# Graph aggregation layer with residual, layer norms and top-one expert routing

A Trainium2 kernel in raw Bass, and a series of changes to it. Each change is traced through the code, then its result is given.

SP stores layer-normalised rows in `xn_dram`, and Pool gathers them per edge by indirect DMA into the three sections of `xring`. DVE builds weighted one-hot matrices, PE multiplies the gathered rows with them, and DVE adds the results from PSUM into `agg`, a ring of NS = 8 slots of SLOT = 640 columns. DVE's main loop runs 129 steps, 104 gathers and 25 groups of 512 nodes, and reads each step's kind and indices, and a group step's columns, from `steps_i`. A group step takes the finished sums, and PE, DVE and ACT compute the messages, normalisation, hidden layer and gate logits and extend the per-expert lists; afterwards node tiles are gathered by expert, multiplied with `wd` and scattered to `out`. Counting semaphores order the engines, and `Ticker` orders dependent DVE instructions.

## The inputs

The reference program's inputs, by name, type and shape:

~~~text
x: float32 [12500, 256]
src: int32 [212500]
dst: int32 [212500]
edge_weight: float32 [212500]
L0_gnn_W: float32 [256, 256]
L0_gnn_b: float32 [256]
L0_ffn_W1: float32 [256, 1024]
L0_ffn_b1: float32 [1024]
L0_ffn_Wg: float32 [1024, 8]
L0_ffn_bg: float32 [8]
L0_ffn_Wd: float32 [8, 1024, 256]
L0_ffn_bd: float32 [8, 256]
~~~

## The kernel

This version passes the check below. Parts that the changes do not touch are left out, as marked.

~~~python
from contextlib import ExitStack
import concourse.bass as bass
from concourse import mybir
F32 = mybir.dt.float32
I32 = mybir.dt.int32
ALU = mybir.AluOpType
ACT = mybir.ActivationFunctionType
AX = mybir.AxisListType
DVE = mybir.EngineType.DVE
PE = mybir.EngineType.PE
P = 128
N = 12500
C = 256
KC = C // P
HID = 1024
HC = HID // P
E = 8
EPS = 1e-5
GROUP = 512
QB = GROUP // P
NF = -(-N // GROUP)
NODES = NF * GROUP
NB = NODES // P
EDGES = 212500
STEP_TILES = 16
NG = -(-EDGES // (P * STEP_TILES))
SECTIONS = 3
OCT = 8
OCTS = STEP_TILES // OCT
SPAN = 80
LANES = 32
HALF_LANES = LANES // 2
TILES = NG * STEP_TILES
TABLE = TILES + STEP_TILES
STEPS = NG + NF
SLOT = GROUP + P
NS = 1 << (2 + -(-STEP_TILES * P // GROUP) - 1).bit_length()
ACC0 = STEP_TILES
MM0 = SECTIONS * STEP_TILES
GATE_COLS = LANES
ROW = C + HID + E
LOGITS = C + HID
LN_ROWS = 10
LN_CHUNKS = NB // LN_ROWS
NT = (N + E * (P - 1)) // P
RING2 = 4
ROUNDS = NT // RING2
REACH = GROUP // P + 1
LIST_COLS = E * REACH
LIST_WIDTH = -(-N // P) + REACH + 1
IOTA = max(P, STEPS, NB, NT)
PAD_ROW = N + (-N) % 64
RSQRT_MAGIC = float(0x5F3759DF)
RSQRT_LINKS = 13
FFN_LINKS = 8 + RSQRT_LINKS
LIST_LINKS = 15
class Ticker:
    def __init__(self, eng, sem, base, between=None):
        self.eng, self.sem, self.base, self.n, self.between = eng, sem, base, 0, between
    def __call__(self, ins):
        self.n += 1
        ins.then_inc(self.sem, 1)
        if self.between:
            self.between()
        self.eng.wait_ge(self.sem, self.base + self.n)
def build(nc, x, srcT, dstT, wT, gnn_WT, gnn_b, W1, b1T, Wg, bg, Wd, bd, out):
    assert PAD_ROW + P <= NODES and NB % LN_ROWS == 0
    ctx = ExitStack()
    with ctx:
        def sb(name, shape, dt=F32):
            return ctx.enter_context(nc.sbuf_tensor(name, shape, dt))
        def psum(name, shape=(P, 512), dt=F32):
            return ctx.enter_context(nc.psum_tensor(name, list(shape), dt))
        def sem(name):
            return ctx.enter_context(nc.semaphore(name))
        xn_dram = nc.dram_tensor("xn_table", (NODES, C), F32, kind="Internal").ap()
        row_dram = nc.dram_tensor("row_table", (NODES, ROW), F32, kind="Internal").ap()
        big = sb("big", [P, NB * C])
        ln_rows = big[:, :].rearrange("p (r c) -> p r c", c=C)
        xring = big[:, 0:SECTIONS * STEP_TILES * C].rearrange("p (t c) -> p t c", c=C)
        agg0 = SECTIONS * STEP_TILES * C
        agg = big[:, agg0:agg0 + KC * NS * SLOT].rearrange("p (k n) -> p k n", k=KC)
        wd = big[:, 0:E * HC * C].rearrange("p (a c) -> p a c", c=C)
        after_wd = E * HC * C
        bd_bc = big[:, after_wd:after_wd + E * C]
        after_wd = max(after_wd + E * C, agg0 + KC * NS * SLOT)
        slot_at = after_wd + 2 * QB * C + GROUP
        assert slot_at + QB * P <= NB * C
        xg, xn2 = (big[:, after_wd + a * QB * C:after_wd + (a + 1) * QB * C].rearrange("p (q c) -> p q c", c=C)
                   for a in range(2))
        gate_parts = big[:, after_wd + 2 * QB * C:slot_at]
        slot_oh = big[:, slot_at:slot_at + QB * P].rearrange("p (q n) -> p q n", n=P)
        src_i = sb("src_i", [P, TABLE], I32)
        w_f = sb("w_f", [P, TABLE])
        rel_f = sb("rel_f", [P, TABLE])
        shift_f = sb("shift_f", [P, TILES // OCT])
        off_i = sb("off_i", [1, TILES], I32)
        octs_i = sb("octs_i", [1, NG, 2 + OCTS], I32)
        steps_i = sb("steps_i", [P, STEPS, 6], I32)
        stage = sb("stage", [P, SECTIONS, STEP_TILES], I32)
        parts = sb("parts", [P, OCTS, C])
        sel = parts[:, :, :].rearrange("p a b -> p (a b)").rearrange("p (s n) -> p s n", n=P)
        place = sb("place", [P, OCTS, SPAN])
        iota2 = sb("iota2", [P, 2, LANES])
        selv = sb("sel_narrow", [P, SECTIONS * STEP_TILES * LANES])
        wt = sb("wt", [P, KC, C])
        w1 = sb("w1", [P, KC, HID])
        b1 = sb("b1", [P, HC])
        wg = sb("wg", [P, HC, GATE_COLS])
        fold = sb("fold", [P, E])
        gnn_b_bc = sb("gnn_b_bc", [P, C])
        bg_bc = sb("bg_bc", [P, E])
        zero_col = sb("zero_col", [P, KC])
        ident = sb("ident", [P, P])
        ones = sb("ones", [P, P])
        upper = sb("upper", [P, P])
        iota_i = sb("iota_i", [P, IOTA], I32)
        iota = sb("iota", [P, IOTA])
        part_i = sb("part_i", [P, 1], I32)
        part = sb("part", [P, 1])
        hidT = sb("hidT", [P, HC, GROUP])
        rows = sb("rows", [P, QB, ROW])
        aggs = sb("aggs", [P, KC, GROUP])
        xn2T = sb("xn2T", [P, KC, GROUP])
        stats = sb("stats", [P, 2 * LN_ROWS, 6])
        meanvar = sb("meanvar", [P, NB, 2])
# ... lines 127 to 187 left out
        s_pass = sem("pool_waits_passed")
        s_pass_dve = sem("dve_waits_passed")
        s_gath = [sem(f"gathered{h}") for h in range(SECTIONS)]
        s_sel = sem("sel_ready")
# ... lines 192 to 249 left out
        psY2 = [psT2[i][0][:, 0:C] for i in range(RING2)]
        def load_values(ap, engine, top):
            return nc.values_load_multi_w_load_instructions(ap, engines=(engine,), min_val=0, max_val=top)[1]
        def step_field(load, k, a, b, engine, top):
            return load(steps_i[0:1, bass.ds(k, 1), a:b].rearrange("a b c -> a (b c)"), engine, top)
        def load_columns(ap, engine, top):
            return nc.values_load_multi_w_load_instructions(
                ap, engines=(engine,), min_val=0, max_val=top,
                skip_runtime_bounds_check_because="columns and kinds are worked out within their bounds")[1]
        block = ctx.enter_context(nc.Block())
        @block.sync
        def _(sp):
# ... lines 262 to 269 left out
            for c in range(LN_CHUNKS):
                sp.wait_ge(s_ln_applied, (c + 1) * LN_ROWS)
                sp.dma_start(xnr[:, c * LN_ROWS:(c + 1) * LN_ROWS, :],
                             ln_rows[:, c * LN_ROWS:(c + 1) * LN_ROWS, :]).then_inc(s_xn_stored, 16)
            sp.dma_start(w_f[:, :], wT[:, :]).then_inc(s_weights, 16)
            sp.dma_start(wt[:, :, :], gnn_WT.rearrange("(k p) o -> p k o", p=P)).then_inc(s_weights, 16)
            sp.dma_start(w1[:, :, :], W1.rearrange("(k p) h -> p k h", p=P)).then_inc(s_weights, 16)
            sp.dma_start(wg[:, :, :], Wg.rearrange("(c p) e -> p c e", p=P)).then_inc(s_weights, 16)
            sp.dma_start(b1[:, :], b1T[:, :]).then_inc(s_weights, 16)
# ... lines 279 to 281 left out
            sp.wait_ge(s_xn_stored, 16 * LN_CHUNKS)
            sp.dma_start(xg[:, :, :], x[0:GROUP, :].rearrange("(q p) c -> p q c", p=P)).then_inc(s_xg, 16)
            def store_x2(f):
                sp.wait_ge(s_xn2, f + 1)
                sp.dma_start(row_dram[bass.ds(f * GROUP, GROUP), 0:C].rearrange("(q p) c -> p q c", p=P),
                             xg[:, :, :]).then_inc(s_x2_st, 16)
                sp.wait_ge(s_x2_st, f * 16 + 16)
            def load_x(f):
                sp.dma_start(xg[:, :, :], x[bass.ds(f * GROUP, GROUP), :]
                             .rearrange("(q p) c -> p q c", p=P)).then_inc(s_xg, 16)
            def store_rows(f):
                sp.wait_ge(s_rows, f + 1)
                sp.dma_start(row_dram[bass.ds(f * GROUP, GROUP), C:ROW].rearrange("(q p) c -> p q c", p=P),
                             rows[:, :, C:ROW]).then_inc(s_rows_st, 16)
                sp.wait_ge(s_rows_st, f * 16 + 16)
                sp.sem_inc(s_rows_free, 1)
# ... lines 298 to 304 left out
            store_rows(NF - 2)
            sp.wait_ge(s_edge_mm, TILES + MM0)
            sp.wait_ge(s_ffn, (NF - 1) * FFN_LINKS + 2)
            for e in range(E):
                sp.dma_start(wd[:, e * HC:(e + 1) * HC, :],
# ... lines 310 to 313 left out
        def _(pool):
            nc.gpsimd.memset(ones[:, :], 1.0).then_inc(s_pool_c, 1)
            nc.gpsimd.iota(iota_i[:, :], [[1, IOTA]], base=0, channel_multiplier=0).then_inc(s_pool_c, 1)
            nc.gpsimd.iota(part_i[:, :], [[0, 1]], base=0, channel_multiplier=1).then_inc(s_pool_c, 1)
            pool.wait_ge(s_pool_c, 3)
            nc.gpsimd.affine_select(out=ident[:, :], in_=ones[:, :], compare_op=ALU.is_equal, fill=0.0,
# ... lines 320 to 324 left out
            def gather_section(g):
                h = g % SECTIONS
                for j in range(STEP_TILES):
                    if j % (STEP_TILES // 2) == 0:
                        pool.wait_ge(s_edge_mm, g * STEP_TILES + STEP_TILES // 2 + j)
                    nc.gpsimd.indirect_dma_start(
                        out=xring[:, h * STEP_TILES + j, :], out_offset=None, in_=xn_dram[:, :],
                        in_offset=bass.IndirectOffsetOnAxis(
                            ap=src_i[:, g * STEP_TILES + j:g * STEP_TILES + j + 1], axis=0)
                    ).then_inc(s_gath[h], 16)
            for g in range(NG):
                gather_section(g)
            def gather_routed(t, i):
                pool.wait_ge(s_r2free, t + 1)
                pool.sem_inc(s_pass, 1)
                nc.gpsimd.tensor_copy(st_in[:, i:i + 1], perm_i[:, bass.ds(t, 1)]).then_inc(s_st2, 1)
                pool.wait_ge(s_st2, t + 1)
                pool.sem_inc(s_pass, 1)
                nc.gpsimd.indirect_dma_start(
                    out=grow[i], out_offset=None, in_=row_dram[:, :],
                    in_offset=bass.IndirectOffsetOnAxis(ap=st_in[:, i:i + 1], axis=0)).then_inc(s_g2[i], 16)
            def scatter_routed(t, i):
                pool.wait_ge(s_o2, t + 1)
                pool.sem_inc(s_pass, 1)
                nc.gpsimd.indirect_dma_start(
                    out=out[:, :], out_offset=bass.IndirectOffsetOnAxis(ap=st_out[:, i:i + 1], axis=0),
                    in_=ybuf[i], in_offset=None, bounds_check=N - 1, oob_is_err=False).then_inc(s_st[i], 16)
            pool.wait_ge(s_perm, 1)
            pool.wait_ge(s_rows_free, NF + 1)
            for i in range(RING2):
                gather_routed(i, i)
# ... lines 356 to 366 left out
        def _(act):
# ... lines 368 to 375 left out
            def copy_xn2T(f):
                for k in range(KC):
                    act.wait_ge(s_xt, f * KC + k + 1)
                    nc.scalar.activation(xn2T[:, k, :], psH[k][:, :], ACT.Identity).then_inc(s_xtc, 1)
            def hidden(f):
                for c in range(HC):
                    act.wait_ge(s_h, f * HC + c + 1)
                    nc.scalar.activation(hidT[:, c, :], psH[c % 2][:, :], ACT.Gelu,
                                         bias=b1[:, c:c + 1]).then_inc(s_gelu, 1)
                act.wait_ge(s_gp, f + 1)
                nc.scalar.activation(gate_parts[:, :], psG[:, :], ACT.Identity).then_inc(s_gc, 1)
# ... lines 387 to 391 left out
            def routed_act(t, i):
# ... lines 393 to 398 left out
                nc.scalar.activation(expv[:, i, :], grow[i][:, LOGITS:ROW], ACT.Exp,
                                     bias=negmax[:, i:i + 1], accum_out=esum[:, i:i + 1]).then_inc(s_e2, 1)
            with act.Fori(0, ROUNDS) as r:
                for i in range(RING2):
                    routed_act(r * RING2 + i, i)
            for t in range(ROUNDS * RING2, NT):
                routed_act(t, t % RING2)
        @block.tensor
        def _(pe):
            pe.sem_inc(s_edge_mm, MM0)
            pe.wait_ge(s_pool_c, 5)
            pe.wait_ge(s_masks, 1)
            nc.tensor.matmul(psG[:, 0:2 * STEPS + 2 * NG], ones[:, :], step_masks,
                             start=True, stop=True).then_inc(s_cnt_mm, 1)
            pe.wait_ge(s_weights, 16 * 7)
            pe.wait_ge(s_tabs, 1)
            def gather_step(g, h):
                pe.wait_ge(s_gath[h], (g + (SECTIONS - h)) * STEP_TILES * 16 // SECTIONS)
                wide, = load_columns(octs_i[0:1, bass.ds(g, 1), 0:1].rearrange("a b c -> a (b c)"), PE, 1)
                with pe.If(wide == 0):
                    pe.wait_ge(s_narrow, g + 1)
                    for o in range(OCTS):
                        for odd in range(2):
                            for j in range(OCT // 2):
                                t = h * STEP_TILES + o * OCT + 2 * j + odd
                                mm = nc.tensor.matmul(psQ[j * LANES:(j + 1) * LANES, o * C:(o + 1) * C],
                                                      sel_narrow[:, t, :], xring[:, t, :],
                                                      start=(odd == 0), stop=(odd == 1))
                    mm.then_inc(s_edge_mm, STEP_TILES)
                    pe.wait_ge(s_parts, g + 1)
                    for o in range(OCTS):
                        for k in range(KC):
                            at = (o * KC + k) * SPAN
                            mm = nc.tensor.matmul(psW[:, at:at + SPAN], parts[:, o, k * P:(k + 1) * P],
                                                  place[:, o, :], start=True, stop=True)
                    mm.then_inc(s_placed, 1)
                with pe.If(wide == 1):
                    for j in range(STEP_TILES):
                        n = g * STEP_TILES + j
                        pe.wait_ge(s_sel, n + 1)
                        pe.wait_ge(s_acc, n + ACC0 - 1)
                        for k in range(KC):
                            mm = nc.tensor.matmul(psE[j % 2][:, k * P:(k + 1) * P],
                                                  xring[:, h * STEP_TILES + j, k * P:(k + 1) * P],
                                                  sel[:, j % 2, :], start=True, stop=True)
                        mm.then_inc(s_edge_mm, 1)
                    pe.sem_inc(s_placed, 1)
            def rank_list(b):
                pe.wait_ge(s_chosen, b + 1)
                oh = chosen[:, :, :].rearrange("p q e -> p (q e)")
                at, total = list_rank, list_total
                nc.tensor.matmul(psE[0][:, at], upper[:, :], oh, start=True, stop=False)
                for d in range(1, QB):
                    nc.tensor.matmul(psE[0][:, at.start + d * E:at.stop], ones[:, :], oh[:, 0:(QB - d) * E],
                                     start=False, stop=(d == QB - 1))
                for q in range(QB):
                    mm = nc.tensor.matmul(psE[0][:, total], ones[:, :], oh[:, q * E:(q + 1) * E],
                                          start=(q == 0), stop=(q == QB - 1))
                mm.then_inc(s_rank, 1)
            def extend_list(b):
                pe.wait_ge(s_rank_oh, b + 1)
                for q in range(QB):
                    mm = nc.tensor.matmul(psE[0][:, list_new], slot_oh[:, q, :], col_oh[:, q, :],
                                          start=(q == 0), stop=(q == QB - 1))
                mm.then_inc(s_list, 1)
            def messages(f):
                pe.wait_ge(s_aggs, f + 1)
                for q in range(QB):
                    for k in range(KC):
                        mm = nc.tensor.matmul(psA[q // 2][:, (q % 2) * C:(q % 2 + 1) * C],
                                              aggs[:, k, q * P:(q + 1) * P], wt[:, k, :],
                                              start=(k == 0), stop=(k == KC - 1))
                mm.then_inc(s_z, 1)
            def transpose_xn2(f):
                pe.wait_ge(s_xn2, f + 1)
                for k in range(KC):
                    for q in range(QB):
                        mm = nc.tensor.transpose(psH[k][:, q * P:(q + 1) * P],
                                                 xn2[:, q, k * P:(k + 1) * P], ident[:, :])
                    mm.then_inc(s_xt, 1)
            def hidden(f, following=None):
                rank_list(f)
                pe.wait_ge(s_xtc, f * KC + KC)
                for c in range(HC):
                    if c == 3 and following is not None:
# ... lines 484 to 530 left out
            def transposes(t3, i):
                pe.wait_ge(s_g2[i], t3 * 16 + 16)
                for k in range(2):
                    for j in range(4):
                        c = 4 * k + j
                        mm = nc.tensor.transpose(psT2[i][k][:, j * P:(j + 1) * P],
                                                 grow[i][:, C + c * P:C + (c + 1) * P], ident[:, :])
                    mm.then_inc(s_t2, 1)
            def product(t, i):
                e8 = pe.value_load(texp_i[0:1, bass.ds(t, 1), 0:1].rearrange("a b c -> a (b c)"),
                                   min_val=0, max_val=(E - 1) * HC)
                pe.wait_ge(s_c2, t * 2 + 2)
                for c in range(HC):
                    mm = nc.tensor.matmul(psY2[i], hT2[i][:, c, :], wd[:, bass.ds(e8 + c, 1), :],
                                          start=(c == 0), stop=(c == HC - 1))
                mm.then_inc(s_y2, 1)
# ... lines 547 to 558 left out
        def _(dve):
            def moments(link, mv, stats):
                n = mv.shape[1]
                diff, squares = nhalf[:, 0:n], newton[:, 0:n]
# ... lines 563 to 568 left out
                link(nc.vector.scalar_tensor_tensor(out=mv[:, :, 1], in0=squares, scalar=1.0 / C, in1=diff,
                                                    op0=ALU.mult, op1=ALU.add))
            def rsqrt(link, y, var):
                n = y.shape[1]
                v, a = nhalf[:, 0:n], newton[:, 0:n]
# ... lines 574 to 582 left out
                def __init__(self):
                    self.row = 0
                def __call__(self):
                    c, j = divmod(self.row, LN_ROWS)
                    if c < LN_CHUNKS and c <= self.last_chunk:
                        if j == 0:
                            dve.wait_ge(s_ln_load[c], 16)
                        nc.vector.bn_stats(stats[:, (c % 2) * LN_ROWS + j, :],
                                           ln_rows[:, self.row, :]).then_inc(s_ln_stat, 1)
                        self.row += 1
# ... lines 593 to 671 left out
            next_i, third = octs_i[0:1, :, 1 + OCTS], span_tile[0:1, :].bitcast(I32)
            tick(nc.vector.tensor_scalar(next_i, iota_i[0:1, 0:NG], 1.0, None, ALU.add))
            tick(nc.vector.tensor_scalar(third, next_i, 171.0, None, ALU.mult))
            tick(nc.vector.tensor_scalar(third, third, 9, None, ALU.logical_shift_right))
            tick(nc.vector.scalar_tensor_tensor(out=next_i, in0=third, scalar=-float(SECTIONS), in1=next_i,
                                                op0=ALU.mult, op1=ALU.add))
            nc.vector.tensor_scalar(next_i, next_i, float(STEP_TILES * LANES), None, ALU.mult)
            nc.vector.tensor_copy(u[2].bitcast(I32), psG[:, 0:STEPS])
            tick(nc.vector.tensor_copy(u[3].bitcast(I32), psG[:, STEPS:2 * STEPS]))
            is_group, groups, gathers, section, prev = (a.bitcast(I32) for a in (u[2], u[3], u[4], u[5], u[0]))
            nc.vector.tensor_scalar(prev, groups, float(NS - 1), None, ALU.add)
            tick(nc.vector.tensor_tensor(gathers, iota_i[:, 0:STEPS], groups, ALU.subtract))
            nc.vector.tensor_scalar(prev, prev, NS - 1, None, ALU.bitwise_and)
            tick(nc.vector.tensor_scalar(section, gathers, 171.0, None, ALU.mult))
            tick(nc.vector.tensor_scalar(section, section, 9, None, ALU.logical_shift_right))
            tick(nc.vector.scalar_tensor_tensor(out=section, in0=section, scalar=-float(SECTIONS), in1=gathers,
                                                op0=ALU.mult, op1=ALU.add))
            is_first, earlier = u[1].bitcast(I32), u[6].bitcast(I32)
            tick(nc.vector.tensor_scalar(is_first, groups, 0.0, None, ALU.is_equal))
            tick(nc.vector.tensor_tensor(is_first, is_first, is_group, ALU.mult))
            tick(nc.vector.scalar_tensor_tensor(out=section, in0=is_group, scalar=float(SECTIONS), in1=section,
                                                op0=ALU.mult, op1=ALU.max))
            nc.vector.tensor_tensor(steps_i[:, :, 0], section, is_first, ALU.add)
            tick(nc.vector.tensor_scalar(earlier, groups, -1.0, 0.0, ALU.add, ALU.max))
            tick(nc.vector.tensor_tensor(earlier, gathers, earlier, ALU.subtract))
            tick(nc.vector.tensor_tensor(earlier, earlier, is_group, ALU.mult))
            nc.vector.tensor_tensor(steps_i[:, :, 1], gathers, earlier, ALU.subtract)
            nc.vector.tensor_copy(steps_i[:, :, 2], gathers)
            slots = is_first
            tick(nc.vector.tensor_scalar(slots, groups, NS - 1, None, ALU.bitwise_and))
            nc.vector.tensor_copy(steps_i[:, :, 3], groups)
            nc.vector.tensor_scalar(steps_i[:, :, 4], slots, float(SLOT), None, ALU.mult)
            tick(nc.vector.tensor_scalar(steps_i[:, :, 5], prev, float(SLOT), float(GROUP), ALU.mult, ALU.add))
            dve.wait_ge(s_weights, 16 * 7)
            def narrow_onehots(g, start):
                n = STEP_TILES // 2
                nc.vector.tensor_tensor(
                    selv[:, bass.ds(start, STEP_TILES * LANES)].rearrange("p (t h n) -> p t h n", h=2, n=LANES),
                    iota2[:, :, :].unsqueeze(1).to_broadcast([P, n, 2, LANES]),
                    rel_f[:, bass.ds(g * STEP_TILES, STEP_TILES)].rearrange("p (t h) -> p t h", h=2)
                    .unsqueeze(3).to_broadcast([P, n, 2, LANES]),
                    ALU.is_equal).then_inc(s_narrow_eq, 1)
            def narrow_weights(g, start):
                both = selv[:, bass.ds(start, STEP_TILES * LANES)].rearrange("p (t n) -> p t n", n=LANES)
                dve.wait_ge(s_narrow_eq, g + 1)
                nc.vector.tensor_tensor(
                    both, both,
                    w_f[:, bass.ds(g * STEP_TILES, STEP_TILES)].unsqueeze(2).to_broadcast([P, STEP_TILES, LANES]),
                    ALU.mult).then_inc(s_narrow, 1)
            narrow_onehots(0, 0)
            narrow_weights(0, 0)
            dve.wait_ge(s_xn_stored, 16 * LN_CHUNKS)
            nc.vector.memset(agg, 0.0).then_inc(s_acc, ACC0)
            nc.vector.memset(lists[:, :, :], 0.0)
            nc.vector.memset(count[:, :], 0.0)
            nc.vector.memset(full_i[:, :], 0)
            nc.vector.memset(chosen[:, :, :], 0.0).then_inc(s_chosen, 1)
            nc.vector.memset(node1[:, 0:QB], 0.0)
            nc.vector.tensor_scalar(column0[:, :], iota[:, 0:E], -float(REACH), None, ALU.mult)
            nc.vector.tensor_scalar(e_rank[:, :], iota[:, 0:E], -1.0, float(E), ALU.mult, ALU.add)
            tick(nc.vector.tensor_scalar(node1[:, QB:], iota[:, 0:NB], float(P), part[:, 0:1], ALU.mult, ALU.add))
            tick(nc.vector.tensor_scalar(valid[:, :], node1[:, QB:], float(N), None, ALU.is_lt))
            tick(nc.vector.scalar_tensor_tensor(out=node1[:, QB:], in0=node1[:, QB:], scalar=1.0, in1=valid[:, :],
                                                op0=ALU.add, op1=ALU.mult))
            dve.wait_ge(s_acc, ACC0)
            nc.vector.memset(stats[:, :, :], 0.0).then_inc(s_tabs, 1)
            def gather_step(g):
                wide, *at, start = load_columns(octs_i[0:1, bass.ds(g, 1), :].rearrange("a b c -> a (b c)"), DVE,
                                        (NS - 1) * SLOT + GROUP - 1)
                start = start.with_bounds(min_val=0, max_val=(SECTIONS - 1) * STEP_TILES * LANES)
                with dve.If(wide == 0):
                    def accumulate(o):
                        dve.wait_ge(s_acc, g * STEP_TILES + o * OCT + ACC0)
                        win = agg[:, :, bass.ds(at[o], SPAN)]
                        nc.vector.tensor_tensor(win, psW[:, o * KC * SPAN:(o + 1) * KC * SPAN]
                                                .rearrange("p (k n) -> p k n", k=KC),
                                                win, ALU.add).then_inc(s_acc, OCT)
                    nc.vector.tensor_tensor(
                        place[:, :, :], iota[:, 0:SPAN].unsqueeze(1).to_broadcast([P, OCTS, SPAN]),
                        shift_f[:, bass.ds(g * OCTS, OCTS)].unsqueeze(2).to_broadcast([P, OCTS, SPAN]),
                        ALU.is_equal)
                    dve.wait_ge(s_edge_mm, g * STEP_TILES + STEP_TILES + MM0)
                    nc.vector.tensor_copy(parts[:, :, :], psQ[:, :].rearrange("p (o c) -> p o c", c=C)).then_inc(s_parts, 1)
                    narrow_onehots(g + 1, start)
                    dve.wait_ge(s_placed, g + 1)
                    for o in range(OCTS):
                        accumulate(o)
                    narrow_weights(g + 1, start)
                    dve.sem_inc(s_sel, STEP_TILES)
                with dve.If(wide == 1):
                    with dve.Fori(0, STEP_TILES // 2) as r:
                        for i in range(2):
                            n = g * STEP_TILES + r * 2 + i
                            nc.vector.tensor_scalar(sel[:, i, :], iota[:, 0:P], rel_f[:, bass.ds(n, 1)],
                                                    w_f[:, bass.ds(n, 1)], ALU.is_equal, ALU.mult).then_inc(s_sel, 1)
                            off, = load_columns(off_i[0:1, bass.ds(n, 1)], DVE, (NS - 1) * SLOT + GROUP - 1)
                            dve.wait_ge(s_edge_mm, n + 1 + MM0)
                            dve.wait_ge(s_acc, n + ACC0)
                            dve.sem_inc(s_pass_dve, 1)
                            win = agg[:, :, bass.ds(off, P)]
                            nc.vector.tensor_tensor(win, psE[i][:, 0:KC * P].rearrange("p (k n) -> p k n", k=KC),
                                                    win, ALU.add).then_inc(s_acc, 1)
                    dve.sem_inc(s_parts, 1)
                    narrow_onehots(g + 1, start)
                    narrow_weights(g + 1, start)
            def take_sums(link, f, g, slot, spill):
                dve.wait_ge(s_acc, g * STEP_TILES + ACC0)
                dve.sem_inc(s_pass_dve, 1)
                here, before = agg[:, :, bass.ds(slot, GROUP)], agg[:, :, bass.ds(spill, P)]
                link(nc.vector.tensor_copy(aggs[:, :, :], here))
                nc.vector.tensor_tensor(aggs[:, :, 0:P], aggs[:, :, 0:P], before, ALU.add).then_inc(s_aggs, 1)
                dve.wait_ge(s_aggs, f + 1)
                nc.vector.tensor_scalar(here, zero_col[:, :].unsqueeze(2).to_broadcast([P, KC, GROUP]), 0.0, None,
                                        ALU.add)
                link(nc.vector.tensor_scalar(before, zero_col[:, :].unsqueeze(2).to_broadcast([P, KC, P]), 0.0,
                                             None, ALU.add))
            def rank_choices(tie, b):
                dve.wait_ge(s_chosen, b + 1)
                dve.wait_ge(s_rank, b + 1)
                dve.sem_inc(s_pass_dve, 1)
                rank, first, slot, column = (route_q[:, a, :] for a in (0, 1, 2, 3))
                rank_i, slot_i, tile_i = (route_q[:, a, :].bitcast(I32) for a in (4, 5, 6))
                tie(nc.vector.tensor_tensor(route_a[:, :, :],
                                            psE[0][:, list_rank].rearrange("p (q e) -> p q e", e=E),
                                            count[:, :].unsqueeze(1).to_broadcast([P, QB, E]), ALU.add))
                nc.vector.tensor_tensor(route_b[:, :, :], chosen[:, :, :],
                                        column0[:, :].unsqueeze(1).to_broadcast([P, QB, E]), ALU.mult)
                tie(nc.vector.tensor_tensor(route_a[:, :, :], route_a[:, :, :], chosen[:, :, :], ALU.mult))
                nc.vector.tensor_reduce(first, route_b[:, :, :], AX.X, ALU.add)
                tie(nc.vector.tensor_reduce(rank, route_a[:, :, :], AX.X, ALU.add))
                tie(nc.vector.tensor_copy(rank_i, rank))
                nc.vector.tensor_scalar(slot_i, rank_i, P - 1, None, ALU.bitwise_and)
                tie(nc.vector.tensor_scalar(tile_i, rank_i, P.bit_length() - 1, None, ALU.logical_shift_right))
                nc.vector.tensor_copy(slot, slot_i)
                tie(nc.vector.tensor_tensor(column, tile_i, first, ALU.subtract))
                nc.vector.tensor_tensor(col_oh[:, :, :],
                                        iota[:, 0:LIST_COLS].unsqueeze(1).to_broadcast([P, QB, LIST_COLS]),
                                        column.unsqueeze(2).to_broadcast([P, QB, LIST_COLS]), ALU.is_equal)
                for q in range(QB):
                    o = nc.vector.tensor_scalar(slot_oh[:, q, :], iota[:, 0:P], slot[:, q:q + 1],
                                                node1[:, bass.ds(b * QB + q, 1)], ALU.is_equal, ALU.mult)
                o.then_inc(s_rank_oh, 1)
            def add_to_lists(tie, b):
                dve.wait_ge(s_list, b + 1)
                dve.sem_inc(s_pass_dve, 1)
                full = load_columns(full_i[0:1, :], DVE, LIST_WIDTH - REACH)
                tie(nc.vector.tensor_tensor(count[:, :], psE[0][:, list_total], count[:, :], ALU.add))
                for e in range(E):
                    win = lists[:, e, bass.ds(full[e], REACH)]
                    at = list_new.start + e * REACH
                    o = nc.vector.tensor_tensor(win, psE[0][:, at:at + REACH], win, ALU.add)
                o.then_inc(s_listed, 1)
                dve.wait_ge(s_listed, b + 1)
                tie(nc.vector.tensor_copy(full_i[:, :], count[:, :]))
                tie(nc.vector.tensor_scalar(full_i[:, :], full_i[:, :], P.bit_length() - 1, None,
                                            ALU.logical_shift_right))
                tie(nc.vector.scalar_tensor_tensor(out=column0[:, :], in0=iota[:, 0:E], scalar=-float(REACH),
                                                   in1=full_i[:, :], op0=ALU.mult, op1=ALU.add))
            def choose(tie, f):
                lg = rows[:, :, LOGITS:ROW]
                best = route_q[:, 0, :]
                tie(nc.vector.tensor_reduce(best, lg, AX.X, ALU.max))
                tie(nc.vector.tensor_tensor(route_a[:, :, :], lg, best.unsqueeze(2).to_broadcast([P, QB, E]),
                                            ALU.is_equal))
                tie(nc.vector.tensor_tensor(route_a[:, :, :], route_a[:, :, :],
                                            e_rank[:, :].unsqueeze(1).to_broadcast([P, QB, E]), ALU.mult))
                tie(nc.vector.tensor_reduce(best, route_a[:, :, :], AX.X, ALU.max))
                tie(nc.vector.tensor_tensor(route_b[:, :, :], route_a[:, :, :],
                                            best.unsqueeze(2).to_broadcast([P, QB, E]), ALU.is_equal))
                nc.vector.tensor_tensor(chosen[:, :, :], route_b[:, :, :],
                                        valid[:, bass.ds(f * QB, QB)].unsqueeze(2).to_broadcast([P, QB, E]),
                                        ALU.mult).then_inc(s_chosen, 1)
            def normalize(link, f):
                dve.wait_ge(s_z, f + 1)
                dve.wait_ge(s_xg, f * 16 + 16)
                x2 = xg[:, :, :]
                for a in range(2):
                    o = nc.vector.tensor_tensor(x2[:, 2 * a:2 * a + 2, :],
                                                psA[a][:, :].rearrange("p (q c) -> p q c", c=C),
                                                x2[:, 2 * a:2 * a + 2, :], ALU.add)
                link(o)
                link(nc.vector.tensor_tensor(x2, x2, gnn_b_bc[:, :].unsqueeze(1).to_broadcast([P, QB, C]), ALU.add))
                for q in range(QB):
                    o = nc.vector.bn_stats(stats[:, q, :], x2[:, q, :])
                link(o)
                moments(link, meanvar[:, 0:QB, :], stats)
                rsqrt(link, rstd[:, 0:QB], meanvar[:, 0:QB, 1])
                for q in range(QB):
                    o = nc.vector.tensor_scalar(xn2[:, q, :], x2[:, q, :], meanvar[:, q, 0:1],
                                                rstd[:, q:q + 1], ALU.subtract, ALU.mult)
                o.then_inc(s_xn2, 1)
            def second_part(tie, f):
                dve.wait_ge(s_rows_free, f + 1)
                dve.sem_inc(s_pass_dve, 1)
                for i in range(2 * QB):
                    half, q = i // QB, i % QB
                    dve.wait_ge(s_tr, f * (2 * QB) + i + 1)
                    nc.vector.tensor_copy(rows[:, q, C + half * 512:C + (half + 1) * 512],
                                          psA[i % 2][:, :]).then_inc(s_ev, 1)
                dve.wait_ge(s_g, f + 1)
                lg = rows[:, :, LOGITS:ROW]
                nc.vector.tensor_tensor(lg, psE[0][:, 0:QB * E].rearrange("p (q e) -> p q e", e=E),
                                        bg_bc[:, :].unsqueeze(1).to_broadcast([P, QB, E]), ALU.add
                                        ).then_inc(s_lg, 1)
                dve.wait_ge(s_lg, f + 1)
                dve.wait_ge(s_ev, f * (2 * QB) + 2 * QB)
                dve.sem_inc(s_rows, 1)
                choose(tie, f)
            with dve.Fori(0, STEPS) as k:
                kind, n = step_field(load_values, k, 0, 2, DVE, NG)
                with dve.If(kind >= SECTIONS):
                    g, f = step_field(load_values, k, 2, 4, DVE, NG)
                    slot, spill = step_field(load_columns, k, 4, 6, DVE, NS * SLOT)
                    f = f.with_bounds(min_val=0, max_val=NF - 1)
                    slot = slot.with_bounds(min_val=0, max_val=(NS - 1) * SLOT)
                    spill = spill.with_bounds(min_val=0, max_val=(NS - 1) * SLOT + GROUP)
                    link = Ticker(dve, s_ffn, f * FFN_LINKS)
                    take_sums(link, f, g, slot, spill)
                    normalize(link, f)
                    assert link.n == FFN_LINKS, link.n
                with dve.If(kind == SECTIONS):
                    before = n.with_bounds(min_val=0, max_val=NF - 2)
                    tie = Ticker(dve, s_rt, before * LIST_LINKS)
                    rank_choices(tie, before)
                    add_to_lists(tie, before)
                    second_part(tie, before)
                    assert tie.n == LIST_LINKS, tie.n
                with dve.If(kind < SECTIONS):
                    gather_step(n.with_bounds(min_val=0, max_val=NG - 1))
            tie = Ticker(dve, s_rt, (NF - 1) * LIST_LINKS)
            rank_choices(tie, NF - 1)
            add_to_lists(tie, NF - 1)
            second_part(tie, NF - 1)
            rank_choices(tie, NF)
            add_to_lists(tie, NF)
            route = Ticker(dve, s_rt, (NF - 1) * LIST_LINKS + tie.n)
            nc.vector.tensor_scalar(part1, part[:, :], float(PAD_ROW + 1), None, ALU.add)
            e_int = e_mod.bitcast(I32)
            route(nc.vector.tensor_scalar(e_int, count[:, :], float(P - 1), None, ALU.add))
            route(nc.vector.tensor_scalar(e_int, e_int, ~(P - 1) & 0xFFFF, None, ALU.bitwise_and))
            route(nc.vector.tensor_copy(e_pad, e_int))
            route(nc.vector.tensor_tensor_scan(e_cum, ones[:, 0:E], e_pad, 0.0, ALU.mult, ALU.add))
            route(nc.vector.tensor_tensor(e_start, e_cum, e_pad, ALU.subtract))
            route(nc.vector.tensor_scalar(first_i, e_start, 1.0 / P, None, ALU.mult))
            firsts = load_columns(first_i[0:1, :], DVE, NT)
            for e in range(E):
                route(nc.vector.tensor_copy(merged[:, bass.ds(firsts[e], LIST_WIDTH)], lists[:, e, :]))
            route(nc.vector.tensor_scalar(tile0, iota[:, 0:NT], float(P), None, ALU.mult))
            route(nc.vector.tensor_scalar(owner, tile0, e_start[:, 1:2], None, ALU.is_ge))
            for e in range(2, E):
                route(nc.vector.scalar_tensor_tensor(out=owner, in0=tile0, scalar=e_start[:, e:e + 1], in1=owner,
                                                     op0=ALU.is_ge, op1=ALU.add))
            nc.vector.tensor_scalar(texp_i[:, :, 0], owner, float(HC), None, ALU.mult)
            nc.vector.tensor_scalar(texp_i[:, :, 1], owner, float(C), None, ALU.mult)
            node_of = merged[:, 0:NT]
            route(nc.vector.tensor_scalar(empty, node_of, 1.0, -1.0, ALU.min, ALU.mult))
# ... lines 928 to 934 left out
            def row_max(t3, i):
                dve.wait_ge(s_g2[i], t3 * 16 + 16)
                nc.vector.tensor_reduce(negmax[:, i:i + 1], grow[i][:, LOGITS:ROW], AX.X, ALU.max,
                                        negate=True).then_inc(s_n2, 1)
            def routed_tile(t, t3, i, first, last):
                if not last:
# ... lines 941 to 948 left out
                dve.wait_ge(s_y2, t + 1)
                nc.vector.tensor_tensor(tbuf[i], psY2[i], bd_bc[:, bass.ds(e256, C)], ALU.add).then_inc(s_tl, 1)
                dve.wait_ge(s_tl, t + 1)
                dve.wait_ge(s_d2, t + 1)
# ... lines 953 to 965 left out
def kernel(**inputs):
# ... lines 967 to 969 left out
    def edges(name, fill):
        a = np.ascontiguousarray(inputs[name])
        full = np.full((TABLE * P,), fill, a.dtype)
        full[:EDGES] = a
        return np.ascontiguousarray(full.reshape(TABLE, P).T)
# ... lines 975 to 994 left out
    for name, a in arrays.items():
        feeds[f"in_{name}"] = a
        args.append(nc.dram_tensor(f"in_{name}", a.shape, mybir.dt.from_np(a.dtype), kind="ExternalInput").ap())
    args.append(nc.dram_tensor("out_0", (N, C), F32, kind="ExternalOutput").ap())
# ... lines 999 to 1002 left out
~~~

## The check

Each version is built for the chip and then run in the instruction-level simulator with its race detector on. The run must end, and the outputs must be finite and agree with the reference within bounds. A version can fail by a data race (a PSUM bank conflict among them), a semaphore race, a deadlock, NaN or inf, wrong values, a read of memory that it has not written, or a refusal by the build. The simulator fills memory that was never written with NaN and refuses most reads of bytes that still belong to an earlier tile.

## Change 1, to the kernel above

~~~diff
--- before.py
+++ after.py
@@ -29,7 +29,9 @@
 OCTS = STEP_TILES // OCT
 SPAN = 80
 LANES = 32
+COVER = 2
 HALF_LANES = LANES // 2
+FILL = 8
 TILES = NG * STEP_TILES
 TABLE = TILES + STEP_TILES
 STEPS = NG + NF
@@ -425,6 +427,8 @@
                                                       sel_narrow[:, t, :], xring[:, t, :],
                                                       start=(odd == 0), stop=(odd == 1))
                     mm.then_inc(s_edge_mm, STEP_TILES)
+                    for _ in range(COVER):
+                        nc.tensor.matmul(psW[:, :], ident[:, :], w1[:, 0, 0:512], start=True, stop=True)
                     pe.wait_ge(s_parts, g + 1)
                     for o in range(OCTS):
                         for k in range(KC):
@@ -432,6 +436,8 @@
                             mm = nc.tensor.matmul(psW[:, at:at + SPAN], parts[:, o, k * P:(k + 1) * P],
                                                   place[:, o, :], start=True, stop=True)
                     mm.then_inc(s_placed, 1)
+                    for _ in range(FILL):
+                        nc.tensor.matmul(psA[0][:, :], ident[:, :], w1[:, 0, 0:512], start=True, stop=True)
                 with pe.If(wide == 1):
                     for j in range(STEP_TILES):
                         n = g * STEP_TILES + j
~~~

The change adds COVER matmuls that write all of psW while PE would wait on s_parts, and FILL matmuls that write psA[0] after the increment of s_placed; no later instruction reads their results. Two things are to be checked: whether every accumulate read of psW for the preceding group is ordered before the COVER matmuls, and whether DVE's reads of psA[0] in normalize and second_part are ordered before the FILL matmuls.

In DVE's step g - 1, both `accumulate(o)` calls are issued before `narrow_weights`, whose increment brings `s_narrow` to g + 1. PE passes `pe.wait_ge(s_narrow, g + 1)` before the psQ matmuls, and COVER comes after those. The Trainium skill's page "PSUM — Partial Sum Buffer" states that VectorE's queue is strict FIFO and that matmuls complete in program order. The increment therefore stands behind the psW reads of step g - 1. Within step g the placing matmuls, each with `start=True`, overwrite columns 0 to 319, which is all that accumulate reads after `s_placed`.

FILL stands after `pe.wait_ge(s_parts, g + 1)`. In narrow step g that count is raised by the copy into `parts`, and DVE's one loop issues it after every normalize and second_part of the earlier group steps, so their psA[0] reads are over. The next group step's normalize waits on `s_z`. messages(f) raises it only after `s_aggs` from that same DVE step; its matmuls come behind FILL in PE's own program order and overwrite psA[0] with `start=(k == 0)`. In that step second_part reads psA[0] after normalize has read these messages, so the values that it reads are written to psA[0] later still.

Verdict: it passes the check.

Result: the version passed the check.

## Change 2, on top of change 1

~~~diff
--- before.py
+++ after.py
@@ -427,8 +427,6 @@
                                                       sel_narrow[:, t, :], xring[:, t, :],
                                                       start=(odd == 0), stop=(odd == 1))
                     mm.then_inc(s_edge_mm, STEP_TILES)
-                    for _ in range(COVER):
-                        nc.tensor.matmul(psW[:, :], ident[:, :], w1[:, 0, 0:512], start=True, stop=True)
                     pe.wait_ge(s_parts, g + 1)
                     for o in range(OCTS):
                         for k in range(KC):
~~~

The change deletes the COVER matmuls into psW from the narrow branch of PE's gather_step, so that the wait on s_parts directly follows the matmuls into psQ. Two things are to be checked: whether the placing matmuls write every column of psW that accumulate reads, and whether the wait on s_parts orders those matmuls after the preceding group's accumulate reads of psW.

The placing loop uses `at = (o * KC + k) * SPAN` with o and k each 0 or 1. Its four matmuls write columns 0-79, 80-159, 160-239 and 240-319 of psW, on all 128 partitions, each with `start=True, stop=True`. accumulate(0) reads columns 0 to 159 and accumulate(1) columns 160 to 319. Every column read is written in the same step, and because each matmul overwrites, no sum contained anything that COVER had left.

In narrow step g, `s_parts` reaches g + 1 through the `tensor_copy` into `parts`. DVE issues that copy after the accumulates of step g - 1, and by the strict FIFO of VectorE's queue, stated in the Trainium skill's page "PSUM — Partial Sum Buffer", those psW reads precede its completion. If the preceding group was wide, it read psE, whose psE[1] is psW, and DVE issues that copy after those reads too. The deleted matmuls carried no `then_inc`, so `s_edge_mm` still rises by 16 and `s_placed` by 1 in each narrow step, and accumulate still waits for `s_placed` at g + 1.

Verdict: it passes the check.

Result: the version passed the check.

## Change 3, on top of change 1

~~~diff
--- before.py
+++ after.py
@@ -886,9 +886,9 @@
             with dve.Fori(0, STEPS) as k:
                 kind, n = step_field(load_values, k, 0, 2, DVE, NG)
                 with dve.If(kind >= SECTIONS):
-                    g, f = step_field(load_values, k, 2, 4, DVE, NG)
-                    slot, spill = step_field(load_columns, k, 4, 6, DVE, NS * SLOT)
-                    f = f.with_bounds(min_val=0, max_val=NF - 1)
+                    g, = step_field(load_values, k, 2, 3, DVE, NG)
+                    slot, spill = step_field(load_columns, k, 3, 5, DVE, NS * SLOT)
+                    f = (n + (SECTIONS + 1) - kind).with_bounds(min_val=0, max_val=NF - 1)
                     slot = slot.with_bounds(min_val=0, max_val=(NS - 1) * SLOT)
                     spill = spill.with_bounds(min_val=0, max_val=(NS - 1) * SLOT + GROUP)
                     link = Ticker(dve, s_ffn, f * FFN_LINKS)
~~~

The change makes DVE's step loop compute f from n and kind instead of loading it, and load slot and spill from fields 3 and 4 of steps_i. Two things are to be checked: whether n + (SECTIONS + 1) - kind equals the group number for the first group and for every later one, and whether fields 3 and 4 of steps_i hold the slot and spill columns that take_sums needs.

On a group step, `earlier` is gathers minus max(groups - 1, 0), so field 1, which is n, holds max(groups - 1, 0). Field 0 holds SECTIONS plus `is_first`: 4 for the first group and 3 for later ones. The new expression gives 0 + 4 - 4 = 0 for the first group and (groups - 1) + 4 - 3 = groups afterwards, so f is right.

The setup still runs `nc.vector.tensor_copy(steps_i[:, :, 3], groups)`, puts slots * 640 in field 4 and the spill column in field 5. Now slot receives the group number and spill receives the slot column. In the first group both are 0, where spill should be 7 * 640 + 512 = 4992. In take_sums, `here` becomes agg columns 0-511 and `before` columns 0-127.

The `tensor_scalar` that clears `here` has no increment, and no wait separates it from the one that clears `before`. Both write agg columns 0-127, which lie in `big`, unordered: a data race. Both store `zero_col`, so the overlap alone would leave a chip's bytes unchanged. The wrong columns also spoil `aggs`, but that shows only in the outputs.

Verdict: it fails with a data race.

Result: the version failed with a data race.

~~~text
RaceCondition: Single-core race (core 0)
WRITE(big) without proper synchronization with prior op WRITE(big) which is DVE instruction #417, but this WRITE is only synchronized with DVE instructions through #416.
Prior Instruction I-8984 : DVE TensorScalarPtr wait:S[aggs_ready]>=R[DVE_tmp_8981] out=[dt.float32@big_set:R[DVE_tmp_8963][[25600, 128], [5120, 2], [1, 512]]] in=[dt.float32@zero_col_set:[[2, 128], [1, 2], [0, 512]], 0] op0=AluOpType.add reverse0=False op1=AluOpType.bypass reverse1=False apply_transpose=False is_tensor_scalar_addr=False is_scalar_tensor_tensor=False is_tensor_tensor_scan=False negate_second_output=False 
[cut]
~~~

## Change 4, on top of change 2

~~~diff
--- before.py
+++ after.py
@@ -434,8 +434,6 @@
                             mm = nc.tensor.matmul(psW[:, at:at + SPAN], parts[:, o, k * P:(k + 1) * P],
                                                   place[:, o, :], start=True, stop=True)
                     mm.then_inc(s_placed, 1)
-                    for _ in range(FILL):
-                        nc.tensor.matmul(psA[0][:, :], ident[:, :], w1[:, 0, 0:512], start=True, stop=True)
                 with pe.If(wide == 1):
                     for j in range(STEP_TILES):
                         n = g * STEP_TILES + j
~~~

The change deletes the FILL matmuls into psA[0] that followed the increment of s_placed in the narrow branch of PE's gather_step. Two things are to be checked: whether every read of psA[0] by normalize and second_part takes values that other PE instructions write, and whether s_narrow, s_parts and s_placed alone still order the accesses to psQ, parts and psW between PE and DVE.

normalize reads psA[0] after `dve.wait_ge(s_z, f + 1)`. messages(f) raises that count, and its q = 0 and q = 1 write columns 0-255 and 256-511 with `start=(k == 0)`, so the first matmul of each pair overwrites what was there. second_part reads psA[0] for i = 0, 2, 4, 6, each after `s_tr` reaches `f * (2 * QB) + i + 1`. The FILL matmuls carried no `then_inc`, so neither `s_z` nor `s_tr` ever counted one, and both reads keep their producers.

`s_narrow` at g + 1 admits the psQ matmuls. `s_edge_mm` then admits DVE's copy of psQ into `parts`, `s_parts` the placing matmuls, and `s_placed` the accumulate reads of psW. For reuse, DVE has waited for `s_placed` at g + 1 before it rewrites `place` or `parts` in step g + 1. PE's next psQ matmuls need `s_narrow` at g + 2, raised by an instruction behind both the psQ copy and the accumulates. VectorE's strict FIFO queue and in-order matmul completion, stated in the Trainium skill's page "PSUM — Partial Sum Buffer", make these counts sufficient without FILL.

Verdict: it passes the check.

Result: the version passed the check.

## Change 5, to the kernel above

~~~diff
--- before.py
+++ after.py
@@ -880,9 +880,9 @@
             with dve.Fori(0, STEPS) as k:
                 kind, n = step_field(load_values, k, 0, 2, DVE, NG)
                 with dve.If(kind >= SECTIONS):
-                    g, f = step_field(load_values, k, 2, 4, DVE, NG)
-                    slot, spill = step_field(load_columns, k, 4, 6, DVE, NS * SLOT)
-                    f = f.with_bounds(min_val=0, max_val=NF - 1)
+                    g, = step_field(load_values, k, 2, 3, DVE, NG)
+                    slot, spill = step_field(load_columns, k, 3, 5, DVE, NS * SLOT)
+                    f = (n + (SECTIONS + 1) - kind).with_bounds(min_val=0, max_val=NF - 1)
                     slot = slot.with_bounds(min_val=0, max_val=(NS - 1) * SLOT)
                     spill = spill.with_bounds(min_val=0, max_val=(NS - 1) * SLOT + GROUP)
                     link = Ticker(dve, s_ffn, f * FFN_LINKS)
~~~

The change has DVE's step loop derive f from n and kind rather than load it, and take slot and spill from fields 3 and 4 of steps_i. Two things are to be checked: whether fields 3 and 4, as the setup code writes them, contain the slot and spill columns used by take_sums, and whether the derived f equals the group number for both kinds of group step.

The setup code fills field 3 with `nc.vector.tensor_copy(steps_i[:, :, 3], groups)`, field 4 with slots times SLOT, and field 5 with prev times SLOT plus GROUP. The new load takes fields 3 and 4, so slot becomes the group number and spill becomes the slot column. For group 0 that makes both 0. The spill wanted there is column 4992, because prev = (0 + 7) & 7 = 7.

The derived f is sound. kind is 4 with n = 0 for the first group, giving 0, and kind is 3 with n = groups - 1 for the others, giving groups.

At group 0, take_sums therefore has `here` = agg columns 0-511 and `before` = columns 0-127. After `dve.wait_ge(s_aggs, f + 1)` it clears `here` with an instruction that increments nothing, then clears `before` at once. The pair needs no wait only while the ranges are disjoint. Here 128 columns of `big` per k are written twice with no order, which is a data race. Both writes copy `zero_col`, so a chip would hold the same bytes; its later sums would still be wrong, with group 1 read from column 1 and not 640.

Verdict: it fails with a data race.

Result: the version failed with a data race.

~~~text
RaceCondition: Single-core race (core 0)
WRITE(big) without proper synchronization with prior op WRITE(big) which is DVE instruction #417, but this WRITE is only synchronized with DVE instructions through #416.
Prior Instruction I-8954 : DVE TensorScalarPtr wait:S[aggs_ready]>=R[DVE_tmp_8951] out=[dt.float32@big_set:R[DVE_tmp_8933][[25600, 128], [5120, 2], [1, 512]]] in=[dt.float32@zero_col_set:[[2, 128], [1, 2], [0, 512]], 0] op0=AluOpType.add reverse0=False op1=AluOpType.bypass reverse1=False apply_transpose=False is_tensor_scalar_addr=False is_scalar_tensor_tensor=False is_tensor_tensor_scan=False negate_second_output=False 
[cut]
~~~
